# A change to a kernel

A Trainium2 kernel in raw Bass. Each change is traced through the code before it is run; then its result is given, and at the end why.

## The inputs

From the reference program:

~~~python
kernel_name = 'mk_gnn_ffn_d2_gnn_r32_20dd61'
~~~

The reference program's inputs, by name, type and shape:

~~~text
x: float32 [3125, 256]
src: int32 [53125]
dst: int32 [53125]
edge_attr_4: float32 [53125, 4]
edge_attr_8: float32 [53125, 8]
node_vec1: float32 [3125, 1]
L0_gnn_eps: float32 [1]
L0_gnn_W1: float32 [256, 512]
L0_gnn_b1: float32 [512]
L0_gnn_W2: float32 [512, 256]
L0_gnn_b2: float32 [256]
L0_gnn_gamma: float32 [256]
L0_gnn_beta: float32 [256]
L0_ffn_gate_w: float32 [256, 16]
L0_ffn_gate_b: float32 [16]
L0_ffn_w1: float32 [16, 256, 512]
L0_ffn_b1: float32 [16, 512]
L0_ffn_w2: float32 [16, 512, 256]
L0_ffn_b2: float32 [16, 256]
L0_ffn_gamma: float32 [256]
L0_ffn_beta: float32 [256]
L1_gnn_sc_w0: float32 [64, 64]
L1_gnn_sc_w1: float32 [64, 64]
L1_gnn_lin1_w0: float32 [64, 64]
L1_gnn_lin1_w1: float32 [64, 64]
L1_gnn_fc_w1: float32 [8, 64]
L1_gnn_fc_w2: float32 [64, 256]
L1_gnn_lin2_w00: float32 [64, 64]
L1_gnn_lin2_w01: float32 [64, 64]
L1_gnn_lin2_w10: float32 [64, 64]
L1_gnn_lin2_w11: float32 [64, 64]
L1_ffn_W1: float32 [256, 1024]
L1_ffn_b1: float32 [1024]
L1_ffn_Wg: float32 [1024, 8]
L1_ffn_bg: float32 [8]
L1_ffn_Wd: float32 [8, 1024, 256]
L1_ffn_bd: float32 [8, 256]
~~~

## The kernel

This version passes the check below. Parts that the changes do not touch are left out, as marked.

~~~python
from contextlib import ExitStack
import math
import concourse.bass as bass
from concourse import mybir
N, D = 3125, 256
E = 53125
P = 125
T = N // P
G = 5
NG = T // G
W = G * P
CUTS = [(0, 313), (313, W)]
# ... lines 13 to 662 left out
        tot_ready, totb_ready, base_ready, rank_ready = (ph.sem(f"{x}_ready") for x in ("tot", "totb", "base", "rank"))
        step = ph.sem("step")
        block = ph.ctx.enter_context(nc.Block())
        flat = m.onehot[:, :, :].rearrange("p e c -> p (e c)")
        @block.tensor
        def _(pe):
            for c, (at, w) in enumerate(chunks):
                last = pe.matmul(ps_tot[0:w, c:c + 1], flat[0:P, at:at + w], k.ones[0:P, 0:1], start=True, stop=True)
            last.then_inc(tot_ready, 1)
            for c, (a, b) in enumerate(cuts):
                last = pe.matmul(ps_rank[c][0:P, 0:b - a], k.tri[0:P, 0:P], flat[0:P, a:b], start=True, stop=True)
            last.then_inc(rank_ready, 1)
            pe.wait_ge(totb_ready, len(chunks))
            for c, (a, b) in enumerate(cuts):
                for q, (at, w) in enumerate(chunks):
                    last = pe.matmul(ps_base[c][:, 0:b - a], totals_b[0:w, q, :], k.below[0:w, OFF - at + a:OFF - at + b],
                                     start=(q == 0), stop=(q == len(chunks) - 1))
            last.then_inc(base_ready, 1)
        @block.vector
        def _(dve):
            done = [0]
            def chain(ins):
                done[0] += 1
                ins.then_inc(step, 1)
                dve.wait_ge(step, done[0])
            dve.wait_ge(tot_ready, 1)
            for c, (at, w) in enumerate(chunks):
                chain(dve.tensor_copy(totals[0:w, c:c + 1], ps_tot[0:w, c:c + 1]))
                dve.tensor_copy(totals_b[0:w, c, :], totals[0:w, c:c + 1].to_broadcast([w, 128])).then_inc(totb_ready, 1)
            dve.wait_ge(base_ready, 1)
            flat_base, flat_rank = (x[:, :, :].rearrange("p e c -> p (e c)") for x in (base, rank))
            for c, (a, b) in enumerate(cuts):
                chain(dve.tensor_copy(flat_base[:, a:b], ps_base[c][:, 0:b - a]))
            chain(dve.tensor_copy(start_e[:, 0:n], base[:, :, 0]))
            chain(dve.memset(start_e[:, n:n + 1], float(N * m.picks)))
            chain(dve.tensor_tensor(count_e[:, :], start_e[:, 1:n + 1], start_e[:, 0:n], ALU.subtract))
            chain(dve.tensor_scalar(blk_n[:, :], count_e[:, :], 1.0 / TOK, (TOK - 1) / TOK - 0.5 + 0.5 / TOK, ALU.mult, ALU.add))
            chain(dve.tensor_scalar(blk_n[:, :], blk_n[:, :], MAGIC, None, ALU.add))
            chain(dve.tensor_scalar(blk_n[:, :], blk_n[:, :], MAGIC, None, ALU.subtract))
            chain(dve.tensor_copy(blk_end[:, 0, :], blk_n[:, :]))
            side, gap = 0, 1
            while gap < n:
                chain(dve.tensor_copy(blk_end[:, 1 - side, 0:gap], blk_end[:, side, 0:gap]))
                chain(dve.tensor_tensor(blk_end[:, 1 - side, gap:n], blk_end[:, side, gap:n], blk_end[:, side, 0:n - gap], ALU.add))
                side, gap = 1 - side, 2 * gap
            end = blk_end[:, side, :]
            chain(dve.tensor_tensor(pad[:, :], end, blk_n[:, :], ALU.subtract))
            chain(dve.scalar_tensor_tensor(pad[:, :], pad[:, :], float(TOK), start_e[:, 0:n], ALU.mult, ALU.subtract))
            chain(dve.tensor_tensor(base[:, :, :], base[:, :, :], pad[:, :].unsqueeze(2).to_broadcast([128, n, cols]), ALU.add))
            dve.wait_ge(rank_ready, 1)
            for c, (a, b) in enumerate(cuts):
                chain(dve.tensor_tensor(flat_rank[0:P, a:b], ps_rank[c][0:P, 0:b - a], flat_base[0:P, a:b], ALU.add))
            chain(dve.tensor_tensor(flat_rank[0:P, :], flat_rank[0:P, :], flat[0:P, :], ALU.mult))
            chain(dve.tensor_reduce(slot_f[0:P, :], rank[0:P, :, :].rearrange("p e c -> p c e"), AX.X, ALU.add))
            chain(dve.tensor_copy(m.slot_i[0:P, :], slot_f[0:P, :]))
            chain(dve.tensor_tensor(cmp[:, :, :], k.iota[:, 0:m.blocks].unsqueeze(2).to_broadcast([128, m.blocks, n]),
                                    end.unsqueeze(1).to_broadcast([128, m.blocks, n]), ALU.is_ge))
            chain(dve.tensor_reduce(blk_f[:, :], cmp[:, :, :], AX.X, ALU.add))
            chain(dve.tensor_scalar(blk_f[:, :], blk_f[:, :], float(n - 1), None, ALU.min))
            chain(dve.tensor_copy(m.block_expert[:, :], blk_f[:, :]))
def send_rows(nc, k, m, bias_dram, base, target, beta=None):
    K = m.picks
    with Phase(nc, f"{m.name}_send") as ph:
        bias = ph.sb("bias", [m.n, D])
        mix, mix_w = ph.sb("mix", [128, G, m.n, K]), ph.sb("mix_w", [128, G, m.n])
        mix_t = ph.sb("mix_t", [m.n, G, P])
        ps_m = [ph.ps(f"m{b}", [128, 128]) for b in range(2)]
        ps_b = [ph.ps(f"b{j}", [128, D]) for j in range(G)]
        gate, bias_in, sent = ph.sem("gate"), ph.sem("bias_in"), ph.sem("sent")
        mix_made, mixed, mix_turned, mix_kept, bias_sum, based = (
            ph.sem(x) for x in ("mix_made", "mixed", "mix_turned", "mix_kept", "bias_sum", "based"))
        block = ph.ctx.enter_context(nc.Block())
        @block.sync
        def _(sp):
            sp.dma_start(bias[:, :], bias_dram).then_inc(bias_in, 16)
        @block.vector
        def _(dve):
            def add_biases(i):
                for j in range(G):
                    dve.wait_ge(bias_sum, i * G + j + 1)
# ... lines 743 to 754 stand in the diff
                    dve.tensor_reduce(mix_w[0:P, j, :], mix[0:P, j, :, :], AX.X, ALU.add).then_inc(mixed, 1)
# ... lines 756 to 761 stand in the diff
            add_biases(NG - 1)
        @block.scalar
        def _(act):
            with act.Fori(0, NG) as i:
                for j in range(G):
                    act.wait_ge(mix_turned, i * G + j + 1)
                    pass_on(act, gate)
                    act.activation(mix_t[:, j, :], ps_m[j % 2][0:m.n, 0:P], ACT.Copy).then_inc(mix_kept, 1)
        @block.tensor
        def _(pe):
            pe.wait_ge(bias_in, 16)
            def tiles(i, first=False):
                for j in range(G):
                    pe.wait_ge(mixed, i * G + j + 1)
                    if not first or j >= 2:
                        pe.wait_ge(mix_kept, i * G + (j - 1 if j else 0))
                    pe.transpose(ps_m[j % 2][0:m.n, 0:P], mix_w[0:P, j, :], k.ident[0:P, 0:P]).then_inc(mix_turned, 1)
                for j in range(G):
                    pe.wait_ge(mix_kept, i * G + j + 1)
                    if not first:
                        pe.wait_ge(based, i * G + j - G + 1)
                    pe.matmul(ps_b[j][0:P, :], mix_t[:, j, :], bias[:, :], start=True, stop=True).then_inc(bias_sum, 1)
            tiles(0, first=True)
            with pe.Fori(1, NG) as i:
                tiles(i)
        @block.gpsimd
        def _(pool):
            for t in range(T):
                for q in range(K):
                    pool.indirect_dma_start(
                        m.rows, bass.IndirectOffsetOnAxis(ap=m.slot_i[0:P, t * K + q:t * K + q + 1].bitcast(U32), axis=0),
                        k.xn_sb[0:P, t, :], None).then_inc(sent, 16)
            pool.wait_ge(sent, T * K * 16)
def run_experts(nc, k, m, w1_dram, w2_dram, bias_row, function):
    HC = m.hid // 128
    S = 4
    with Phase(nc, f"{m.name}_run") as ph:
        n_w1 = S if m.own_w1 else 1
        w1 = [ph.sb(f"w1_{s}", [128, 2, m.hid]) for s in range(n_w1)]
        w2 = [ph.sb(f"w2_{s}", [128, HC, D]) for s in range(S)]
        rows = [ph.sb(f"rows{s}", [128, D]) for s in range(S)]
        rows_t = [ph.sb(f"rows_t{b}", [128, 2, TOK]) for b in range(2)]
        hid = [ph.sb(f"hid{b}", [128, HC, TOK]) for b in range(2)]
        res = [ph.sb(f"res{s}", [128, D]) for s in range(S)]
        HB = HC // 4
        ps_t = [ph.ps(f"t{b}", [128, 2, TOK]) for b in range(2)]
        ps_h = [[ph.ps(f"h{b}{c}", [128, 4, TOK]) for c in range(HB)] for b in range(2)]
        ps_r = [ph.ps(f"r{b}", [128, D]) for b in range(2)]
        w1_in, w2_in, rows_in, stored = (ph.sems(x, S) for x in ("w1_in", "w2_in", "rows_in", "stored"))
        turned, kept, hid_sum, hid_made, res_sum, res_made = (
            ph.sem(x) for x in ("turned", "kept", "hid_sum", "hid_made", "res_sum", "res_made"))
        gate = ph.sem("gate")
        block = ph.ctx.enter_context(nc.Block())
        turns = m.blocks // S
        @block.sync
        def _(sp):
            if not m.own_w1:
                sp.dma_start(w1[0][:, :, :], w1_dram.rearrange("(c p) h -> p c h", p=128)).then_inc(w1_in[0], 16)
            def turn(i, first=False):
                for s in range(S):
                    n = i * S + s
                    e = sp.value_load(m.block_expert[0:1, ds(n, 1)], min_val=0, max_val=m.n - 1)
                    if not first:
                        sp.wait_ge(res_sum, n - S + 1)
                        pass_on(sp, gate)
                    sp.dma_start(rows[s][:, :], m.rows[ds(n * TOK, TOK), :]).then_inc(rows_in[s], 16)
                    if m.own_w1:
                        sp.dma_start(w1[s][:, :, :], w1_dram[ds(e, 1), :, :].rearrange("o (c p) h -> p (o c) h", p=128))\
                          .then_inc(w1_in[s], 16)
                    sp.dma_start(w2[s][:, :, :], w2_dram[ds(e, 1), :, :].rearrange("o (c p) h -> p (o c) h", p=128))\
                      .then_inc(w2_in[s], 16)
            turn(0, first=True)
            with sp.Fori(1, turns) as i:
                turn(i)
        @block.tensor
        def _(pe):
            if not m.own_w1:
                pe.wait_ge(w1_in[0], 16)
            def landed(sems, i, s):
                pe.wait_ge(sems[s % S], i * 16 + (16 if s >= 0 else 0))
# ... lines 842 to 944 left out
        first, rest, down = ph.sb("first", [128, T, m.n]), ph.sb("rest", [128, T, m.n]), ph.sb("down", [128, m.n])
# ... lines 946 to 1753 left out
~~~

## The check

Each version is built for the chip and then run in the instruction-level simulator with its race detector on. The run must end, and the outputs must be finite and agree with the reference within bounds. A version can fail by a data race, a semaphore race, a deadlock, NaN or inf, wrong values, a read of memory that it has not written, or a refusal by the build. The simulator fills memory that was never written with NaN and refuses most reads of bytes that still belong to an earlier tile. The race detector takes semaphore waits and drains, with what follows from them, as order. Queue order serves between TensorE's matmuls and transposes, except in the row-tile case below; on another engine it does not order a compute instruction's write after an earlier compute instruction's read, whatever the distance. It also counts as data races, when nothing orders them, two engines on one PSUM bank and 32-partition quadrant, reads included; two matmuls from different row tiles of one tiling mode into one bank and quadrant; and two Pool instructions in which different Q7 cores both read or both write the same 16 partitions, the cores being counted from each operand's start partition. A wait on an engine's compute instruction covers its earlier compute instructions. Most reads of SBUF or PSUM bytes last written under another tensor's name are refused, padding included.

## Change 1, to the kernel above

~~~diff
--- before.py
+++ after.py
@@ -743,12 +743,12 @@
                     pass_on(dve, gate)
                     dve.tensor_tensor(row(target, i * G + j), ps_b[j][0:P, :], row(base, i * G + j), ALU.add).then_inc(based, 1)
             def turn(i, first=False):
-                if not first:
-                    add_biases(i - 1)
                 for j in range(G):
                     cols = ds((i * G + j) * K, K)
                     dve.tensor_tensor(mix[0:P, j, :, :], m.onehot[0:P, :, cols],
                                       m.prob[0:P, cols].unsqueeze(1).to_broadcast([P, m.n, K]), ALU.mult).then_inc(mix_made, 1)
+                if not first:
+                    dve.wait_ge(mix_turned, i * G)
                 dve.wait_ge(mix_made, i * G + G)
                 pass_on(dve, gate)
                 for j in range(G):
@@ -756,6 +756,8 @@
                 if beta is not None:
                     group = k.x_sb[0:P, ds(i * G, G), :]
                     dve.tensor_tensor(group, group, beta[0:P, :].unsqueeze(1).to_broadcast([P, G, D]), ALU.add)
+                if not first:
+                    add_biases(i - 1)
             turn(0, first=True)
             with dve.Fori(1, NG) as i:
                 turn(i)
~~~

### Trace

1. The diff, hunk by hunk.
   - Hunk 1, removal: `add_biases(i - 1)` leaves the head of `turn(i)`. It holds waits on `bias_sum`, `pass_on(dve, gate)`, reads of `ps_b[j]` and `base`, writes of `target`, and increments of `based`.
   - Hunk 1, addition: `dve.wait_ge(mix_turned, i * G)`, after the five writes of `mix[:, j]` and before the wait on `mix_made`.
   - Hunk 2: `add_biases(i - 1)` now follows the five `tensor_reduce` instructions and the optional `beta` add on `k.x_sb`.
   - No shape, bank or allocation changes. T = 25, G = 5, NG = 5.

2. Is `mix_w` still protected from overwriting?
   - The reduces of turn i write `mix_w[0:P, j, :]`, and PE's transposes of group i-1 read it.
   - The transposes carry `.then_inc(mix_turned, 1)`, five per group.
   - Turn 1 waits for 5, turn 2 for 10, turn 4 for 20, each being every transpose of the earlier groups.
   - The new wait precedes the reduces, so `dve.wait_ge(mix_turned, i * G)` closes this one.

3. Can the new wait deadlock?
   - At i = 1, the transposes of `tiles(0, first=True)` need `mixed` 1 to 5 from turn 0, plus `mix_kept` from ACT. Its matmuls need no `based`.
   - PE then enters `tiles(1)`. Its transposes need `mixed` 6 to 10, which DVE posts before `add_biases(0)`.
   - Its matmuls need `based` 1 to 5, which `add_biases(0)` posts once `bias_sum` reaches 1 to 5, already given by `tiles(0)`.
   - At i = 2, DVE waits for `mix_turned` 10; those transposes precede the matmuls of `tiles(1)` on PE. At i = 4 the target is 20, from `tiles(3)`.
   - The final `add_biases(NG - 1)` needs `bias_sum` 21 to 25, and `based` reached 20 at the end of turn 4. No cycle.

4. Are the `ps_b` banks still apart?
   - A matmul of group i into `ps_b[j]` waits `based` >= (i-1)*G + j + 1, posted by the DVE read of group i-1.
   - The DVE read waits `bias_sum` at its own count. The pairing is by counts and does not depend on where the call stands in `turn`. Closed.

5. What did the removed block order for `mix`?
   - `tensor_reduce(mix_w[0:P, j, :], mix[0:P, j, :, :], ...)` in turn i-1 reads `mix`. The products of turn i overwrite the same single-buffered bytes.
   - Before, `add_biases(i - 1)` stood between them, waiting for `bias_sum` i*G. PE posts those only after `pe.wait_ge(mixed, ...)` has seen all five reduces of turn i-1. So the wait proved the reads finished before the products began.

6. Does anything still order that pair at i = 1?
   - DVE's sequence is: turn 0 products, wait `mix_made` 5, `pass_on`, five reduces (`mixed` 1 to 5), perhaps the `beta` add, loop entry, then the turn 1 product into `mix[0:P, 0]`.
   - `turn(0, first=True)` calls no `add_biases`, so no printed wait or `pass_on` lies between the reduces and that product.
   - The new `mix_turned` wait would prove the reduces done, since transposes follow `mixed`, but it stands after all five products. The `mix_made` wait also comes after them.
   - The reads and the overwrites are on one non-TensorE engine, where the check does not let queue order stand for a compute instruction's write after an earlier compute instruction's read. The Trainium skill's VectorE page says the DRAIN between its instructions is a start-to-start gap and not a visibility fence; it gives no rescue here.
   - The pair stays unordered: a data race on `mix`.

7. Does a middle trip close it?
   - Before turn 2's products, the end of turn 1 runs `add_biases(0)`, whose last wait is `bias_sum` 5. That proves `mixed` 5, the reduces of turn 0 only; turn 1's reduces are `mixed` 6 to 10.
   - At turn 4, `add_biases(2)` proves `mixed` 15, and turn 3's reduces are 16 to 20. One group is short every time.
   - The body of `pass_on` is left out. Were it to drain, it could order later trips, but step 6's pair has none between. Whether loop entry adds order is not printed either.

8. The `beta` add and the `base`/`target` rows.
   - `row` is left out. By the printed indices, `beta` touches group i while `add_biases(i - 1)` handles group i-1, so moving the call past this add does not make the two groups meet.
   - The older add on group i-1 still precedes its use, with more instructions between. No value change is seen.

9. Ranking. The counts reach their targets and values would match in queue order, so no hang or wrong value is expected first. The certain fault in the printed code is the turn 1 product overwriting `mix` while turn 0's reduce read is unordered with it. The forecast is a data race reported in the send phase; the remaining doubt is the unseen loop entry.

Verdict before the run: it fails with a data race (chance of passing: 8 in 100).

### Result

The version failed with a data race.

~~~text
RaceCondition: Single-core race (core 0)
WRITE(ffn0_send_mix) without proper synchronization with prior op READ(ffn0_send_mix) which is DVE instruction #869, but this WRITE is only synchronized with DVE instructions through #868.
Prior Instruction I-3432 : DVE TensorReduce out=[dt.float32@ffn0_send_mix_w_set:[[80, 125], [1, 16]]] in=[dt.float32@ffn0_send_mix_set:[[160, 125], [2, 16], [1, 2]]] op=AluOpType.add axis=AxisListType.X  update:S[ffn0_send_mixed]++1
Current Instruction I-3443 : DVE TensorTensor out=[dt.float32@ffn0_send_mix_set:[[160, 125], [1, 32]]] in=[dt.bfloat16@ffn0_onehot_set:R[DVE_tmp_3450][[800, 125], [50, 16], [1, 2]], dt.float32@ffn0_prob_set:R[DVE_tmp_3454][[50, 125], [0, 16], [1, 2]]] op=AluOpType.mult  update:S[ffn0_send_mix_made]++1
~~~

## Trying a fix

Steps 5 and 6 found this fault. READ #869, I-3432, is the TensorReduce from `ffn0_send_mix` that raises `mixed`; WRITE I-3443 is a product raising `mix_made`, synchronized only through #868. The repair must prove the previous group's reduces finished before its first product.

~~~diff
--- before.py
+++ after.py
@@ -744,10 +744,11 @@
                     dve.tensor_tensor(row(target, i * G + j), ps_b[j][0:P, :], row(base, i * G + j), ALU.add).then_inc(based, 1)
             def turn(i, first=False):
+                if not first:
+                    dve.wait_ge(mix_turned, i * G)
+                    pass_on(dve, gate)
                 for j in range(G):
                     cols = ds((i * G + j) * K, K)
                     dve.tensor_tensor(mix[0:P, j, :, :], m.onehot[0:P, :, cols],
                                       m.prob[0:P, cols].unsqueeze(1).to_broadcast([P, m.n, K]), ALU.mult).then_inc(mix_made, 1)
-                if not first:
-                    dve.wait_ge(mix_turned, i * G)
                 dve.wait_ge(mix_made, i * G + G)
                 pass_on(dve, gate)
~~~

The moved wait sees every transpose of group i-1, and each transpose waited for its reduce through `mixed`, so both `mix` and `mix_w` are free before turn i writes them. The transposes need no `based` beyond group i-3, posted at the end of turn i-2, so no cycle arises. The added `pass_on` follows the printed pattern; its left-out body is the likely main doubt, with the moved bias adds behind it. Chance of passing: 88 in 100.

The patched version passed the check.

The run confirms that the moved wait, together with the added `pass_on`, orders the reported pair; it was not run on a chip. The patch cures the fault. It orders more than `mix` alone needs: the products now wait for the previous group's transposes, where a wait on `mixed` would serve `mix`, though `mix_w` needs the later count anyway. The later bias adds are kept. The added `pass_on` rests on a left-out body.

## Why change 1 failed

The rule is the check's: off TensorE, queue order does not order a compute instruction's write after an earlier compute instruction's read. Before the change, the `bias_sum` waits in `add_biases(i - 1)` protected `mix`, since they come after PE's waits on `mixed`. The Trainium skill's VectorE page measures stale read-after-write on this engine; here the write follows the read, and harm on a chip was not run and is unclear.

The trace in hindsight. The forecast was right. Steps 5 and 6 decided it, and they hold. Recounted, `mix_turned` targets 5, 10 and 20, `bias_sum` 5 and 15, and reduces 6 to 10 and 16 to 20 agree with the code. Step 7 left open whether loop entry or `pass_on` adds order, and step 8 rested on the left-out `row`. If the reported pair is turn 0's reduce and the first loop product, as is likely, loop entry did not order it. The message does not show the later trips of step 7. Step 3's reading that the counts are reached fits the patched version, which waits for the same counts earlier in the turn.

To carry over. When a block holding waits is moved later in a loop body on a single-buffered tile, find which earlier reads those waits proved finished, and check that any replacement wait stands before the first overwrite.
